# Per-engine ordering of the step plan: a lag table for each engine in place of one shared order

A Trainium2 kernel in raw Bass, reviewed for correctness before it was run.

## The reference

~~~python
import numpy as np
import jax
import jax.numpy as jnp
def _softmax(x, axis=-1):
    return jax.nn.softmax(x, axis=axis)
def _gelu(x):
    return jax.nn.gelu(x, approximate=True)
def _silu(x):
    return jax.nn.silu(x)
def _sigmoid(x):
    return jax.nn.sigmoid(x)
def _layernorm(x, axis=-1, eps=1e-05):
    m = jnp.mean(x, axis=axis, keepdims=True)
    v = jnp.var(x, axis=axis, keepdims=True)
    return (x - m) / jnp.sqrt(v + eps)
def _scatter_add(tgt, idx, src, axis=0):
    return tgt.at[idx].add(src)
def _segment_sum(src, seg, n):
    return jax.ops.segment_sum(src, seg, n)
kernel_name = 'mk_xattn_ffn_d1_seqx_r4_939086'
def setup_inputs(seed: int=0):
    np.random.seed(seed)
    _w = jnp.asarray
    def _rec_inputs():
        import jax
        import jax.numpy as jnp
        _rk = jax.random.key(seed)
        x = -0.0002928 + 1 * jax.random.normal(jax.random.fold_in(_rk, 1), (16, 128, 256), jnp.float32)
        _lenS = 128 - jax.random.randint(jax.random.fold_in(_rk, 7), (16,), 0, max(1, 128 // 4) + 1, jnp.int32)
        _lenS2 = 128 - jax.random.randint(jax.random.fold_in(_rk, 8), (16,), 0, max(1, 128 // 4) + 1, jnp.int32)
        _ctx_1024P = jax.random.normal(jax.random.fold_in(_rk, 11), (16, 16, 256), jnp.float32)
        _ctx_1024c = jax.random.dirichlet(jax.random.fold_in(_rk, 511), 0.3 * jnp.ones((16,), jnp.float32), (16, 128))
        _ctx_1024t = jnp.einsum('bsk,bkd->bsd', _ctx_1024c, _ctx_1024P)
        _ctx_1024t = _ctx_1024t * jax.lax.rsqrt(jnp.mean(jnp.square(_ctx_1024t)) + 1e-12) * 0.953939
        ctx_1024 = -1.39393e-06 + 0.999914 * (_ctx_1024t + 0.3 * jax.random.normal(jax.random.fold_in(_rk, 611), (16, 128, 256), jnp.float32))
        return (x, ctx_1024)
    x, ctx_1024 = _rec_inputs()
    def _L0_xattn_setup():
        import jax, jax.numpy as jnp
        import numpy as np
        D_MODEL = 256
        N_HEAD = 16
        D_HEAD = D_MODEL // N_HEAD
        key = jax.random.key(seed)
        ks = jax.random.split(key, 6)
        B, L, M = (2, 512, 512)
        q = jax.random.normal(ks[0], (B, L, D_MODEL), dtype=jnp.float32)
        kv = jax.random.normal(ks[1], (B, L, D_MODEL), dtype=jnp.float32)
        mem = jax.random.normal(ks[2], (B, M, D_MODEL), dtype=jnp.float32)
        s = 1.0 / np.sqrt(D_MODEL)
        w_q = jax.random.normal(ks[3], (D_MODEL, D_MODEL), dtype=jnp.float32) * s
        w_kv = jax.random.normal(ks[4], (D_MODEL, 2 * D_HEAD), dtype=jnp.float32) * s
        w_concat = jax.random.normal(ks[5], (D_MODEL, D_MODEL), dtype=jnp.float32) * s
        return {'q': q, 'kv': kv, 'mem': mem, 'w_q': w_q, 'w_kv': w_kv, 'w_concat': w_concat}
    _L0_xattn_all = _L0_xattn_setup()
    _L0_xattn_in = {k: v for k, v in _L0_xattn_all.items() if k in ('w_q', 'w_kv', 'w_concat')}
    del _L0_xattn_all
    def _L0_ffn_setup():
        import math
        import jax, jax.numpy as jnp
        import numpy as np
        HIDDEN = 256
        INTER = 1024
        EXPERTS = 8
        B, T = (4, 512)
        EPS = 1e-12
        CAP_FACTOR = 1.0
        MIN_CAP = 4
        def layer_norm(x, g, b, eps=EPS):
            m = jnp.mean(x, axis=-1, keepdims=True)
            v = jnp.var(x, axis=-1, keepdims=True)
            return (x - m) * jax.lax.rsqrt(v + eps) * g + b
        def top1_gate(x, wg, capacity):
            logits = x @ wg
            gates = jax.nn.softmax(logits, axis=-1)
            E = wg.shape[-1]
            idx = jnp.argmax(gates, axis=-1)
            mask1 = jax.nn.one_hot(idx, E, dtype=gates.dtype)
            locations = jnp.cumsum(mask1, axis=0) - mask1
            mask1 = mask1 * (locations < capacity).astype(gates.dtype)
            gates1_s = jnp.sum(gates * mask1, axis=-1)
            loc_s = jnp.sum(locations * mask1, axis=-1).astype(jnp.int32)
            loc_oh = jax.nn.one_hot(loc_s, capacity, dtype=gates.dtype)
            combine = gates1_s[:, None, None] * mask1[:, :, None] * loc_oh[:, None, :]
            dispatch = jax.lax.stop_gradient((combine > 0).astype(x.dtype))
            return (combine, dispatch)
        key = jax.random.key(seed)
        ks = jax.random.split(key, 8)
        s = 0.02
        return {'x': jax.random.normal(ks[0], (B, T, HIDDEN), jnp.float32), 'attn_nw': jnp.ones((HIDDEN,), jnp.float32), 'attn_nb': jnp.zeros((HIDDEN,), jnp.float32), 'wg': jax.random.normal(ks[1], (HIDDEN, EXPERTS), jnp.float32) * s, 'inter_w': jax.random.normal(ks[2], (EXPERTS, HIDDEN, INTER), jnp.float32) * s, 'inter_b': jnp.zeros((EXPERTS, INTER), jnp.float32), 'output_w': jax.random.normal(ks[3], (EXPERTS, INTER, HIDDEN), jnp.float32) * s, 'output_b': jnp.zeros((EXPERTS, HIDDEN), jnp.float32), 'res_inter_w': jax.random.normal(ks[4], (HIDDEN, INTER), jnp.float32) * s, 'res_inter_b': jnp.zeros((INTER,), jnp.float32), 'res_output_w': jax.random.normal(ks[5], (INTER, HIDDEN), jnp.float32) * s, 'res_output_b': jnp.zeros((HIDDEN,), jnp.float32), 'res_coef': jax.random.normal(ks[6], (HIDDEN, 2), jnp.float32) * s}
    _L0_ffn_all = _L0_ffn_setup()
    _L0_ffn_in = {k: v for k, v in _L0_ffn_all.items() if k in ('attn_nw', 'attn_nb', 'wg', 'inter_w', 'inter_b', 'output_w', 'output_b', 'res_inter_w', 'res_inter_b', 'res_output_w', 'res_output_b', 'res_coef')}
    del _L0_ffn_all
    return {'x': x, 'ctx_1024': ctx_1024, 'L0_xattn_w_q': _L0_xattn_in['w_q'], 'L0_xattn_w_kv': _L0_xattn_in['w_kv'], 'L0_xattn_w_concat': _L0_xattn_in['w_concat'], 'L0_ffn_attn_nw': _L0_ffn_in['attn_nw'], 'L0_ffn_attn_nb': _L0_ffn_in['attn_nb'], 'L0_ffn_wg': _L0_ffn_in['wg'], 'L0_ffn_inter_w': _L0_ffn_in['inter_w'], 'L0_ffn_inter_b': _L0_ffn_in['inter_b'], 'L0_ffn_output_w': _L0_ffn_in['output_w'], 'L0_ffn_output_b': _L0_ffn_in['output_b'], 'L0_ffn_res_inter_w': _L0_ffn_in['res_inter_w'], 'L0_ffn_res_inter_b': _L0_ffn_in['res_inter_b'], 'L0_ffn_res_output_w': _L0_ffn_in['res_output_w'], 'L0_ffn_res_output_b': _L0_ffn_in['res_output_b'], 'L0_ffn_res_coef': _L0_ffn_in['res_coef']}
def reference(x, ctx_1024, L0_xattn_w_q, L0_xattn_w_kv, L0_xattn_w_concat, L0_ffn_attn_nw, L0_ffn_attn_nb, L0_ffn_wg, L0_ffn_inter_w, L0_ffn_inter_b, L0_ffn_output_w, L0_ffn_output_b, L0_ffn_res_inter_w, L0_ffn_res_inter_b, L0_ffn_res_output_w, L0_ffn_res_output_b, L0_ffn_res_coef):
    import jax
    import jax.numpy as jnp
    def _L0_xattn_ref(q, kv, mem, w_q, w_kv, w_concat):
        import jax, jax.numpy as jnp
        import numpy as np
        D_MODEL = 256
        N_HEAD = 16
        D_HEAD = D_MODEL // N_HEAD
        B, L, D = q.shape
        c = jnp.concatenate([mem, kv], axis=1)
        qh = (q @ w_q).reshape(B, L, N_HEAD, D_HEAD).transpose(0, 2, 1, 3)
        kvp = c @ w_kv
        k, v = (kvp[..., :D_HEAD], kvp[..., D_HEAD:])
        attn_score = jnp.einsum('bhid,bjd->bhij', qh, k) / np.sqrt(D_HEAD)
        attn_prob = jax.nn.softmax(attn_score, axis=-1)
        out = jnp.einsum('bhij,bjd->bhid', attn_prob, v)
        out = out.transpose(0, 2, 1, 3).reshape(B, L, D)
        return out @ w_concat
    def _L0_ffn_ref(x, attn_nw, attn_nb, wg, inter_w, inter_b, output_w, output_b, res_inter_w, res_inter_b, res_output_w, res_output_b, res_coef):
        import math
        import jax, jax.numpy as jnp
        import numpy as np
        HIDDEN = 256
        INTER = 1024
        EXPERTS = 8
        B, T = (4, 512)
        EPS = 1e-12
        CAP_FACTOR = 1.0
        MIN_CAP = 4
        def layer_norm(x, g, b, eps=EPS):
            m = jnp.mean(x, axis=-1, keepdims=True)
            v = jnp.var(x, axis=-1, keepdims=True)
            return (x - m) * jax.lax.rsqrt(v + eps) * g + b
        def top1_gate(x, wg, capacity):
            logits = x @ wg
            gates = jax.nn.softmax(logits, axis=-1)
            E = wg.shape[-1]
            idx = jnp.argmax(gates, axis=-1)
            mask1 = jax.nn.one_hot(idx, E, dtype=gates.dtype)
            locations = jnp.cumsum(mask1, axis=0) - mask1
            mask1 = mask1 * (locations < capacity).astype(gates.dtype)
            gates1_s = jnp.sum(gates * mask1, axis=-1)
            loc_s = jnp.sum(locations * mask1, axis=-1).astype(jnp.int32)
            loc_oh = jax.nn.one_hot(loc_s, capacity, dtype=gates.dtype)
            combine = gates1_s[:, None, None] * mask1[:, :, None] * loc_oh[:, None, :]
            dispatch = jax.lax.stop_gradient((combine > 0).astype(x.dtype))
            return (combine, dispatch)
        Bx, Tx, M = x.shape
        S = Bx * Tx
        E = wg.shape[-1]
        capacity = max(MIN_CAP, math.ceil(S / E * CAP_FACTOR))
        residual = x.reshape(S, M)
        attn_out = layer_norm(residual, attn_nw, attn_nb)
        combine, dispatch = top1_gate(attn_out, wg, capacity)
        dispatched = jnp.einsum('sec,sm->ecm', dispatch, attn_out)
        h = jax.nn.gelu(jnp.einsum('ecm,emi->eci', dispatched, inter_w) + inter_b[:, None, :], approximate=True)
        expert_out = jnp.einsum('eci,eim->ecm', h, output_w) + output_b[:, None, :]
        moe_out = jnp.einsum('sec,ecm->sm', combine, expert_out)
        rh = jax.nn.gelu(attn_out @ res_inter_w + res_inter_b, approximate=True)
        res_mlp_out = rh @ res_output_w + res_output_b
        coef = jax.nn.softmax(attn_out @ res_coef, axis=-1)
        out = res_mlp_out * coef[:, :1] + moe_out * coef[:, 1:]
        out = out + residual
        return out.reshape(Bx, Tx, M)
    x = x + _L0_xattn_ref(_layernorm(x, axis=-1), ctx_1024, ctx_1024, L0_xattn_w_q, L0_xattn_w_kv, L0_xattn_w_concat)
    x = x + _L0_ffn_ref(_layernorm(x, axis=-1), L0_ffn_attn_nw, L0_ffn_attn_nb, L0_ffn_wg, L0_ffn_inter_w, L0_ffn_inter_b, L0_ffn_output_w, L0_ffn_output_b, L0_ffn_res_inter_w, L0_ffn_res_inter_b, L0_ffn_res_output_w, L0_ffn_res_output_b, L0_ffn_res_coef)
    return x
_drawn_inputs = setup_inputs
def setup_inputs(seed=0):
    import zlib
    import numpy as np
    out = dict(_drawn_inputs(seed))
    spreads = {'L0_ffn_attn_nw': (1.0, 0.6),
     'L0_ffn_attn_nb': (0.0, 0.8),
     'L0_ffn_inter_b': (0.0, 0.8),
     'L0_ffn_output_b': (0.0, 0.8),
     'L0_ffn_res_inter_b': (0.0, 0.8),
     'L0_ffn_res_output_b': (0.0, 0.96)}
    factors = {'L0_ffn_wg': 8.0,
     'L0_ffn_inter_w': 8.0,
     'L0_ffn_output_w': 8.0,
     'L0_ffn_res_coef': 6.85,
     'L0_ffn_res_inter_w': 2.911}
    for name, (base, spread) in spreads.items():
        noise = np.random.default_rng([zlib.crc32(name.encode()), seed]).standard_normal(out[name].shape)
        drawn = base * np.exp(spread * noise) if base else spread * noise
        out[name] = jnp.asarray(drawn.astype(out[name].dtype))
    for name, factor in factors.items():
        out[name] = (out[name] * factor).astype(out[name].dtype)
    return out
~~~

## The kernel before

This version passed the check below.

Parts that the change does not touch are left out, as marked.

~~~python
import concourse.bass as bass
from concourse import mybir
from contextlib import ExitStack
def xattn_moe_ffn_kernel(nc, x, ctx, w_q, w_kv, w_c, nw, nb, wg, inter_w, inter_b, output_w, output_b,
                         res_inter_w, res_inter_b, res_output_w, res_output_b, res_coef, out):
    f32 = mybir.dt.float32
    bf16 = mybir.dt.bfloat16
    f16 = mybir.dt.float16
    u32 = mybir.dt.uint32
    ALU = mybir.AluOpType
    ACT = mybir.ActivationFunctionType
    AX = mybir.AxisListType.X
    P = 128
    NBATCH, L, D = x.shape
    S = NBATCH * L
    DH = w_kv.shape[1] // 2
    NH = D // DH
    E, _, F = inter_w.shape
    KC = D // P
    FC = F // P
    T = 2
    UT = T * P
    U = S // UT
    CAP = -(-S // E)
    assert CAP == UT and L == P and KC == 2
    N = U + E
    REP = 6
    KS = REP * DH
    NG = E + 2
    G = 4 * T
    HG = NH // 4
    C2 = FC // 2
    NAO = 3
    NPS = 6
    VW = 3 * DH + 1
    SETS = 4
    SCALE = float(DH) ** -0.5
    ROW = D + 2
    R_RES, R_NW, R_NB = E * FC, E * FC + FC, E * FC + FC + KC
    NVEC = R_NB + KC
# ... lines 41 to 43 left out
    dram_q = nc.dram_tensor("dram_q", [2, REP, P, KC * UT], bf16).ap()
    dram_k = nc.dram_tensor("dram_k", [2, REP, DH, UT], bf16).ap()
    disp = nc.dram_tensor("dispatched", [E * CAP + S, ROW], f32).ap()
    PERIOD = 32.0
    OWN = [0.0, 14.83, 38.9, 67.3]
    while len(OWN) < U + 3:
        OWN.append(OWN[-1] + PERIOD)
    AT0 = {
# ... lines 52 to 56 left out
        "PV": [4.6, 6.47, 8.23, 10.22, 11.82, 14.03, 15.29, 17.85], "o": [6.72, 9.53, 12.45, 15.99], "oT": [18.92],
        "proj": [20.34], "ln2": [22.4], "core": [23.87], "gate": [29.59], "loc": [37.82], "gw": [2.43],
        "bias": [12.71], "up": [18.3, 19.06, 22.25, 25.8],
        "down": [-1.64, -0.04, 0.29, 3.05, 5.91, 6.8, 10.19, 12.71], "kspill": [-35.6],
        "qspill": [-43.69, -43.49, -43.39], "gather": [-35.16, -34.04],
    }
    AT1 = {
        "load": [-99.55], "ln1": [-62.15], "xn": [-50.95], "ctxT": [-42.13], "xT": [-37.91], "kv": [-40.31],
        "q": [-34.66], "qrest": [-40.27], "qmid": [-28.41], "qlast": [-34.73], "vt": [-30.21],
        "A": [-19.69, -17.73, -15.68, -14.01, -13.84, -12.18, -11.91, -11.52], "M": [-10.41, -9.7],
        "B": [-0.63, 1.24, 4.13, 4.57, 7.09, 8.2, 10.89, 12.79],
        "low": [0.72, 2.0, 3.73, 7.82, 9.64, 10.74, 12.14, 13.85],
        "PV": [3.94, 5.82, 7.6, 9.61, 12.75, 13.45, 14.73, 17.31], "o": [6.44, 9.98, 13.29, 17.32], "oT": [18.38],
        "proj": [19.72], "ln2": [21.77], "core": [23.95], "gate": [26.61], "loc": [39.06], "gw": [14.41],
        "bias": [19.65], "up": [15.33, 16.98, 19.62, 23.21],
        "down": [-0.9, 1.35, 1.75, 5.08, 8.54, 10.31, 13.7, 20.67], "kspill": [-40.35],
        "qspill": [-42.52, -35.18, -34.88], "gather": [-34.05, -33.21],
    }
    AT = {
        "load": [-76.7], "ln1": [-54.8], "xn": [-46.67], "ctxT": [-41.9], "xT": [-40.87], "kv": [-40.43],
        "q": [-38.55], "qrest": [-38.13], "qmid": [-37.44], "qlast": [-37.75], "vt": [-34.97],
        "A": [-16.17, -16.03, -13.98, -13.7, -12.14, -10.48, -10.21, -9.82], "M": [-14.6, -8.02],
        "B": [-0.63, 1.24, 3.97, 4.13, 7.09, 8.2, 10.89, 12.79],
        "low": [-0.08, 0.18, 3.63, 7.8, 9.64, 10.74, 12.14, 13.57],
        "PV": [4.11, 5.98, 7.74, 9.73, 12.42, 13.54, 14.8, 17.36], "o": [4.91, 9.92, 13.48, 16.76], "oT": [18.72],
        "proj": [21.09], "ln2": [21.42], "core": [23.76], "gate": [30.12], "loc": [39.86], "gw": [17.25],
        "bias": [23.76], "up": [17.62, 19.37, 22.16, 25.97],
        "down": [-0.9, 1.07, 1.42, 4.34, 7.37, 8.31, 11.9, 14.56], "kspill": [-35.16],
        "qspill": [-39.35, -37.87, -37.05], "gather": [-31.09, -28.45],
    }
    EARLY = 0.01
    LOADS = {
        "late": [-70.79], "vec": [-39.4], "zero": [-46.04, -45.13, -6.03, -0.66],
        "weights": [0.5, 14.17, 14.73, 27.03, 27.11],
    }
    HALVES = [T] + [1] * (U - 1)
    EXPERT = {
        "period": 17.22, "up": [-2.35, 2.53, 4.67, 9.02],
        "down": [17.14, 18.77, 20.43, 21.32, 23.56, 25.83, 26.3, 28.47], "ein": [9.47], "first": [-3.51],
    }
    steps = []
    def add(time, *step):
        steps.append((time, len(steps), step))
    add(-200, "small")
    add(LOADS["late"][0], "late")
    add(LOADS["vec"][0], "vec")
    for u in range(U):
        at = (AT0, AT1, AT)[min(u, 2)]
        for kind in ("load", "ln1", "xn", "ctxT", "xT", "kv", "q", "qrest", "qmid", "qlast", "vt", "oT", "proj", "ln2",
                     "core", "gate", "loc"):
            if kind != "load" or u >= 2:
                add(OWN[u] + at[kind][0], kind, u)
        free = OWN[u - 2] + 14.6 if u >= 2 else -100
        add(max(OWN[u] + at["kspill"][0], free), "kspill", u)
        for i, phase in enumerate(at["qspill"]):
            add(max(OWN[u] + phase, free + 0.1 * (i + 1)), "qspill", u, i)
        for i in range(T):
            add(max(OWN[u] + at["gather"][i], free + 0.5 + 0.1 * i), "gather", u, i)
        for i in range(T - HALVES[u], T):
            add(OWN[u] + at["M"][i], "M", u, i + HALVES[u] - T)
        for kind in ("A", "B", "low", "PV", "o"):
            for i, phase in enumerate(at[kind]):
                add(OWN[u] + phase, kind, u, i)
        weighed = max(OWN[u + 1] + at["gw"][0] if u + 1 < U else 0, OWN[u] + at["loc"][0] + 0.1)
        add(weighed, "gw", u)
        add(max(OWN[u + 1] + at["bias"][0], weighed + 0.1), "bias", u)
        for c, phase in enumerate(at["up"]):
            add(OWN[u + 1] + phase, "up", u, c)
        for i, phase in enumerate(at["down"]):
            t, q = divmod(i, 4)
            add(OWN[u + 1] + PERIOD + (phase if u >= 2 else at["down"][4 * t] + EARLY * q), "down", u, t, q)
    for b in range(E // 2):
        add(LOADS["zero"][b], "zero", b)
    for e, (own, phase) in enumerate(zip((0, 3, 4, U - 1, U - 1), LOADS["weights"])):
        add(OWN[own] + phase, "wload", e - 1)
    for e in range(E):
        own = OWN[U + 1] + EXPERT["period"] * (e + 1)
        add(OWN[U + 1] + EXPERT["first"][0] if e == 0 else own - EXPERT["ein"][0], "ein", e)
        for c, phase in enumerate(EXPERT["up"]):
            add(own + phase, "up", U + e, c)
        for i, phase in enumerate(EXPERT["down"]):
            add(own + phase, "down", U + e, i // 4, i % 4)
        if e + SETS < E:
            add(own + EXPERT["period"] + 12.5, "wload", e + SETS)
    add(1e6, "end")
    plan = [step for _, _, step in sorted(steps)]
    with ExitStack() as ex:
        def sb(name, shape, dt, stack=ex):
            return stack.enter_context(nc.sbuf_tensor(name, shape, dt))
        ident = sb("ident", [P, P], f32)
        tri = sb("tri", [P, P], bf16)
        ones = sb("ones", [P, P], bf16)
        past = sb("past", [P, NBATCH], f32)
        tokid = sb("tokid", [P, NBATCH], f32)
        desc = sb("desc", [P, T, E], f32)
        zrow = sb("zrow", [P, 2 * T, ROW], f32)
        mhalf = sb("mhalf", [P, T, 2], f32)
        vrow = sb("vrow", [NVEC, P], f32)
        vecT = sb("vecT", [P, NVEC], f32)
        resb = sb("resb", [P, D], f32)
        rbias = sb("rbias", [P, D], f32)
        xs = sb("xs", [P, NBATCH, D], f32)
        stats = sb("stats", [P, NBATCH, 6], f32)
        mv1 = sb("mv1", [P, NBATCH, 2], f32)
# ... lines 161 to 168 left out
        slot = sb("slot", [P, NBATCH], u32)
        core = sb("core", [P, 2, T, ROW], f32)
        ao = sb("ao", [P, NAO, KC, UT], f32)
        h = sb("h", [P, 2, FC, UT], f32)
# ... lines 173 to 237 left out
        mbank = [ex.enter_context(nc.psum_tensor(f"mbank{i}", [P, 512], f32)) for i in range(2)]
        sbank = [ex.enter_context(nc.psum_tensor(f"sbank{i}", [P, 512], f32)) for i in range(2)]
        ubank = [ex.enter_context(nc.psum_tensor(f"ubank{i}", [P, 2, UT], f32)) for i in range(2)]
        pbank = [ex.enter_context(nc.psum_tensor(f"pbank{i}", [P, NH // 2, 64], f32)) for i in range(2)]
        sems = {}
        def sem(name):
            if name not in sems:
                sems[name] = ex.enter_context(nc.semaphore(name))
            return sems[name]
        RING = {"m": mbank, "s": sbank, "u": ubank, "p": pbank}
        FREED = {
            "vec": ("vec_ready", lambda: 1),
            "ctxT": ("ctx_copied", lambda u: u + 1), "xT": ("x_copied", lambda u: u + 1),
            "q": ("q_resid", lambda u: u + 1), "kv": ("kv_copied", lambda u: u + 1),
            "vt": ("v_resid", lambda u: u + 1), "M": ("m_split", lambda u, i: max_steps(u, i) + 1),
            "oT": ("oT_copied", lambda u: u + 1), "proj": ("x1_ready", lambda u: u + 1),
            "cT": ("ao_ready", lambda n: n + 1), "lg": ("gate_read", lambda u: u + 1),
            "loc": ("loc_read", lambda u: u + 1), "down": ("down_read", lambda n, t: T * n + t + 1),
            "A": ("a_read", lambda u, g: G * u + g + 1), "B": ("b_exp", lambda u, g: G * u + g + 1),
            "up": ("gelu_done", lambda n, c: 2 * (C2 * n + c + 1)),
            "PV": ("o_summed", lambda u, b: G // 2 * u + b + 1),
        }
        def uses(kind, *k):
            if kind == "vec":
                return [("m", "vec")]
            if kind in ("ctxT", "xT", "q", "kv", "vt", "M", "oT", "proj", "loc"):
                return [("m", kind) + k]
            if kind == "core":
                return [("m", "cT") + k]
            if kind == "ein":
                return [("m", "cT", U + k[0])]
            if kind == "gate":
                return [("m", "lg") + k]
            if kind == "down":
                return [("m", "down") + k[:2]] if k[2] == 0 else []
            if kind in ("A", "B"):
                return [("s", kind) + k]
            if kind == "up":
                return [("u", "up") + k]
            if kind == "PV":
                return [("p", "PV", k[0], k[1] // 2)] if k[1] % 2 == 0 else []
            return []
        place, before_it, held = {}, {}, {ring: [] for ring in RING}
        for step in plan:
            for ring, *key in uses(*step):
                key, line = tuple(key), held[ring]
                place[key] = RING[ring][len(line) % 2]
                before_it[key] = line[-2] if len(line) >= 2 else None
                line.append(key)
        def maxed(u):
            return 2 * 16 * sum(HALVES[v] == 1 for v in range(u % 2, u + 1, 2))
        block = ex.enter_context(nc.Block())
        @block.sync
        def _(sp):
            def small():
                sp.dma_start(xs[:, 0:T, :], x_v[0]).then_inc(sem("x_in0"), 16)
                sp.dma_start(ctxs[:, 0, :, :], ctx_v[0]).then_inc(sem("ctx_in0"), 16)
                sp.wait_ge(sem("wkv_zero"), 1)
                for part in range(2):
                    sp.dma_start(wkv[:, :, 32 * part:32 * part + DH],
                                 w_kv[:, part * DH:(part + 1) * DH].rearrange("(k p) n -> p k n", p=P))\
                      .then_inc(sem("wkv_in"), 16)
                sp.dma_start(wq_raw[:, :, :], w_q.rearrange("(k p) n -> p k n", p=P)).then_inc(sem("wq_in"), 16)
                sp.dma_start(xs[:, T:2 * T, :], x_v[1]).then_inc(sem("x_in1"), 16)
                sp.dma_start(ctxs[:, 1, :, :], ctx_v[1]).then_inc(sem("ctx_in1"), 16)
            def late():
                sp.dma_start(vrow[0:R_RES, :], inter_b.rearrange("e (c p) -> (e c) p", p=P)).then_inc(sem("vec_in"), 16)
                sp.dma_start(vrow[R_RES:R_NW, :], res_inter_b.rearrange("(c p) -> c p", p=P))\
# ... lines 306 to 312 left out
                sp.dma_start(resb[:, :], res_output_b.partition_broadcast(P)).then_inc(sem("resb_in"), 16)
            def zero(b):
                if b == 0:
                    sp.wait_ge(sem("zrow_ready"), 3)
                sp.dma_start(disp[b * 2 * CAP:(b + 1) * 2 * CAP, :].rearrange("(t p) d -> p t d", p=P),
                             zrow[:, :, :]).then_inc(sem("disp_zero"), 16)
                if b + 1 == E // 2:
                    sp.dma_start(out[S:S + 2 * CAP, :].rearrange("(t p) d -> p t d", p=P), zrow[:, :, 0:D])\
                      .then_inc(sem("acc_out"), 16)
            def load(u):
                sp.wait_ge(sem("ln1_var"), u - 1)
                sp.dma_start(xs[:, T * u:T * u + T, :], x_v[u]).then_inc(sem(f"x_in{u % 2}"), 16)
                sp.wait_ge(sem("ctxT_done"), u - 1)
                sp.dma_start(ctxs[:, u % 2, :, :], ctx_v[u]).then_inc(sem(f"ctx_in{u % 2}"), 16)
            def wload(e):
                if e == 2:
                    sp.wait_ge(sem("x1_ready"), U)
# ... lines 330 to 347 left out
            def q_spill(u, i):
# ... lines 349 to 353 left out
                sp.dma_start(dram_q[r, row:row + times].rearrange("a p c -> p a c"),
                             qpart[:, r, i, :, :, :].rearrange("p t m x -> p (t m x)").unsqueeze(1)
                             .broadcast_to([P, times, T * KC * P])).then_inc(sem(f"q_spill{r}"), 16)
            def gather(u, i):
                r = u % 2
                if i == 0:
# ... lines 360 to 374 left out
                    else:
                        sp.dma_start(row[:, i, :, :], nmax[0:NH, max_steps(u, i) % 2, part, :])\
                          .then_inc(sem(f"half_max{i}"), 16)
            def expert_in(e):
                if e == 0:
                    for r in range(2):
                        sp.wait_ge(sem(f"disp_in{r}"), 16 * T * U // 2)
                sp.dma_start(drow[:, e, :, :], disp[e * CAP:(e + 1) * CAP, :].rearrange("(t p) d -> p t d", p=P))\
                  .then_inc(sem(f"drow_in{e}"), 16)
                sp.dma_start(outb[:, e, :], output_b[e].partition_broadcast(P)).then_inc(sem(f"outb_in{e}"), 16)
            def down(n, t, q):
                if n < U and q == 3:
                    sp.wait_ge(sem("down_read"), T * n + t + 1)
                    sp.dma_start(out_v[T * n + t], xs[:, T * n + t, :]).then_inc(sem("acc_out"), 16)
            def end():
                sp.wait_ge(sem("acc_out"), 16 * (NBATCH + 1))
            calls = {"small": small, "late": late, "zero": zero, "load": load, "wload": wload, "kspill": k_spill, "qspill": q_spill, "gather": gather, "M": maxima, "ein": expert_in,
                     "down": down, "end": end}
            for step in plan:
                if step[0] in calls:
                    calls[step[0]](*step[1:])
        @block.gpsimd
        def _(pool):
            done = [0]
            def own(ins):
                done[0] += 1
                ins.then_inc(sem("pool_step"), 1)
                pool.wait_ge(sem("pool_step"), done[0])
            def small():
                own(pool.memset(ident[:, :], 0.0))
                pool.affine_select(out=ident[:, :], in_=ident[:, :], compare_op=ALU.not_equal, fill=1.0, base=0,
                                   pattern=[[-1, P]], channel_multiplier=1).then_inc(sem("ident_ready"), 1)
                own(pool.memset(mhalf[:, :, :], -0.5))
                own(pool.memset(tri[:, :], 1.0))
                pool.affine_select(out=tri[:, :], in_=tri[:, :], compare_op=ALU.is_gt, fill=0.0, base=0,
                                   pattern=[[1, P]], channel_multiplier=-1).then_inc(sem("route_const"), 1)
                pool.memset(ones[:, :], 1.0).then_inc(sem("route_const"), 1)
# ... lines 412 to 421 left out
                pool.memset(zrow[:, :, D + 1], 0.0).then_inc(sem("zrow_ready"), 1)
            def ln1(u):
                c = slice(T * u, T * u + T)
                pool.wait_ge(sem("ln1_var"), u + 1)
# ... lines 426 to 445 left out
            def q_last(u):
# ... lines 447 to 449 left out
                pool.tensor_tensor(qpart[:, u % 2, 2, :, :, :], qres[:, :, :, :], qpart[:, u % 2, 1, :, :, :], ALU.subtract)\
                    .then_inc(sem("q_parts"), 1)
            def ln2(u):
                c = slice(T * u, T * u + T)
                pool.wait_ge(sem("ln2_var"), u + 1)
# ... lines 455 to 464 left out
            def scatter(u):
# ... lines 466 to 473 left out
                own(pool.tensor_tensor(core[:, u % 2, :, D + 1], gw[:, :], gwk[:, :], ALU.mult))
                pool.tensor_copy(core[:, u % 2, :, D], tokid[:, i:i + T]).then_inc(sem("slot_ready"), 1)
                pool.wait_ge(sem("slot_ready"), u + 1)
                if u == 0:
                    pool.wait_ge(sem("disp_zero"), 16 * (E // 2))
                for t in range(T):
                    i = T * u + t
                    pool.indirect_dma_start(out=disp[:, :], in_=core[:, u % 2, t, :], in_offset=None,
                                            out_offset=bass.IndirectOffsetOnAxis(ap=slot[:, i:i + 1], axis=0))\
                        .then_inc(sem(f"disp_in{u % 2}"), 16)
            def bias(u):
                if u == 0:
                    pool.wait_ge(sem("resb_in"), 16)
                for i in range(T * u, T * u + T):
                    own(pool.tensor_scalar(rbias[:, :], resb[:, :], coef0[:, i:i + 1], None, ALU.mult))
                    pool.tensor_tensor(xs[:, i, :], xs[:, i, :], rbias[:, :], ALU.add).then_inc(sem("xs_ready"), 1)
                    pool.wait_ge(sem("xs_ready"), i + 1)
            def down(n, t, q):
                e = n - U
                if e < 0 or q < 3:
                    return
                if e == 0 and t == 0:
                    pool.wait_ge(sem("acc_out"), 16 * (NBATCH + 1))
                if e >= 1:
                    pool.wait_ge(sem(f"y_out{t}"), 16 * e)
                pool.wait_ge(sem("rowid_ready"), e + 1)
                pool.wait_ge(sem("y_ready"), T * e + t + 1)
                pool.indirect_dma_start(out=out[:, :], in_=yrow[:, e % 2, t, :], in_offset=None, compute_op=ALU.add,
                                        out_offset=bass.IndirectOffsetOnAxis(ap=rowid[:, e, t:t + 1], axis=0))\
                    .then_inc(sem(f"y_out{t}"), 16)
            def end():
                for t in range(T):
                    pool.wait_ge(sem(f"y_out{t}"), 16 * E)
            calls = {"small": small, "ln1": ln1, "xn": norm_x, "kv": k_parts, "qlast": q_last, "ln2": ln2, "core": residual,
                     "gw": scatter, "bias": bias, "down": down, "end": end}
            for step in plan:
                if step[0] in calls:
                    calls[step[0]](*step[1:])
        @block.tensor
        def _(pe):
            def claim(*key):
                earlier = before_it[key]
                if earlier is not None:
                    name, count = FREED[earlier[0]]
                    pe.wait_ge(sem(name), count(*earlier[1:]))
                return place[key]
            def transposes(dst, src, done):
                for kc in range(KC):
                    for t in range(T):
                        o = kc * UT + t * P
                        last = nc.tensor.transpose(dst[:, o:o + P], src[:, t, kc * P:(kc + 1) * P], ident[:, :])
                last.then_inc(sem(done), 1)
            def product(dst, w, v):
                for kc in range(len(w)):
                    last = nc.tensor.matmul(dst, w[kc], v[kc], start=(kc == 0), stop=(kc == len(w) - 1))
                return last
            def chunks(a, cols=slice(None)):
                return [a[:, kc, cols] for kc in range(KC)]
            def vectors():
                pe.wait_ge(sem("ident_ready"), 1)
# ... lines 534 to 540 left out
            def tr_x(u):
                pe.wait_ge(sem("xn_ready"), u + 1)
                transposes(claim("xT", u), xn, "xT_done")
            def kv(u):
                if u == 0:
                    pe.wait_ge(sem("wkv_in"), 32)
                b = claim("kv", u)
                pe.wait_ge(sem("ctx_copied"), u + 1)
                product(b[0:64, 0:UT], chunks(wkv), chunks(ctxT)).then_inc(sem("kv_done"), 1)
            def q(u):
                if u == 0:
# ... lines 552 to 556 left out
                last.then_inc(sem("q_done"), 1)
            def vt(u):
                b = claim("vt", u)
                pe.wait_ge(sem("kv_copied"), u + 1)
# ... lines 561 to 594 left out
            def weigh(u, g):
# ... lines 596 to 607 left out
                last.then_inc(sem("pv_done"), 1)
            def oT(u):
                b = claim("oT", u)
                pe.wait_ge(sem("o_ready"), G // 2 * (u + 1))
                transposes(b, o_rows, "oT_done")
            def proj(u):
                if u == 0:
                    pe.wait_ge(sem("wc_in"), 16)
# ... lines 616 to 624 left out
            def lg(u):
# ... lines 626 to 632 left out
                last.then_inc(sem("lg_done"), 1)
            def loc(u):
                b = claim("loc", u)
                if u == 0:
# ... lines 637 to 642 left out
                last.then_inc(sem("loc_done"), 1)
            def ein(e):
                b = claim("cT", U + e)
                pe.wait_ge(sem(f"drow_in{e}"), 16)
                transposes(b, drow[:, e, :, 0:D], "cT_done")
            def up(n, c):
                w1 = weights(n)[0]
                if c == 0:
# ... lines 651 to 653 left out
                    if n >= U:
                        e = n - U
                        pe.wait_ge(sem(f"we_in{e % SETS}"), 32 * (e // SETS + 1))
                b = claim("up", n, c)
                for j in range(2):
                    f = 2 * c + j
                    last = product(b[:, j, :], chunks(w1, slice(f * P, (f + 1) * P)), chunks(ao[:, n % NAO, :, :]))
                last.then_inc(sem("up_done"), 1)
            def down(n, t, q):
                w2 = weights(n)[1]
                if q == 0:
                    claim("down", n, t)
                    pe.wait_ge(sem("gelu_done"), FC * (n + 1))
                b = place["down", n, t]
                for f in (2 * q, 2 * q + 1):
                    last = nc.tensor.matmul(b[:, 0:D], h[:, n % 2, f, t * P:(t + 1) * P], w2[:, f, :],
                                            start=(f == 0), stop=(f == FC - 1))
                if q == 3:
                    last.then_inc(sem("down_done"), 1)
            calls = {"vec": vectors, "ctxT": tr_ctx, "xT": tr_x, "kv": kv, "q": q, "vt": vt, "A": score_max,
                     "M": max_rows, "B": scores_T, "PV": weigh, "oT": oT, "proj": proj, "core": cT, "gate": lg,
                     "loc": loc, "ein": ein, "up": up, "down": down}
            for step in plan:
                if step[0] in calls:
                    calls[step[0]](*step[1:])
        @block.scalar
        def _(act):
            def copy(dst, src, scale=1.0):
                return nc.scalar.activation(dst, src, ACT.Copy, scale=scale)
            def small():
                act.wait_ge(sem("wq_in"), 16)
                for kc in range(KC):
                    copy(wq[:, kc, :].rearrange("p (m d h) -> p m d h", m=KC, d=DH),
                         wq_raw[:, kc, :].rearrange("p (h m d) -> p m d h", m=KC, d=DH)).then_inc(sem("wq_ready"), 1)
            def ctx_copy(u):
                act.wait_ge(sem("ctxT_done"), u + 1)
                if u >= 1:
                    act.wait_ge(sem("kv_done"), u)
                copy(ctxT[:, :, :], two(place["ctxT", u])).then_inc(sem("ctx_copied"), 1)
            def x_copy(u):
                act.wait_ge(sem("xT_done"), u + 1)
                if u >= 1:
                    act.wait_ge(sem("q_done"), u)
                copy(xT[:, :, :], two(place["xT", u])).then_inc(sem("x_copied"), 1)
            def kv_copy(u):
                act.wait_ge(sem("kv_done"), u + 1)
                if u >= 1:
                    act.wait_ge(sem("k_parts"), u)
                    act.wait_ge(sem("v_done"), u)
                copy(kv32[:, :], place["kv", u][0:64, 0:UT]).then_inc(sem("kv_copied"), 1)
            def q_first(u):
                act.wait_ge(sem("q_done"), u + 1)
                if u >= 2:
                    act.wait_ge(sem(f"q_spill{u % 2}"), 3 * 16 * (u // 2))
                copy(qpart[:, u % 2, 0, :, :, :], by_batch(place["q", u])).then_inc(sem("q_hi"), 1)
            def q_second(u):
                act.wait_ge(sem("q_resid"), u + 1)
                copy(qpart[:, u % 2, 1, :, :, :], qres[:, :, :, :]).then_inc(sem("q_mid"), 1)
            def max_rows(u, i):
# ... lines 713 to 719 left out
                if n >= 4:
                    act.wait_ge(sem(f"m_in{(u - 2) % 2}"), maxed(u - 2))
                copy(nmax[0:rows, n % 2, 0, :], place["M", u, i][0:rows, 0:P], -1.0).then_inc(sem("m_hi"), 1)
            def scores_T(u, g):
                k = G * u + g
# ... lines 725 to 731 left out
                nc.scalar.activation(p32[:, k % 2, :, :], scores, ACT.Exp, scale=SCALE).then_inc(sem("b_exp"), 1)
            def oT(u):
                act.wait_ge(sem("oT_done"), u + 1)
                if u >= 1:
                    act.wait_ge(sem("proj_done"), u)
                copy(oT_s[:, :, :], two(place["oT", u])).then_inc(sem("oT_copied"), 1)
            def affine(n):
                act.wait_ge(sem("cT_done"), n + 1)
# ... lines 740 to 744 left out
                for kc in range(KC):
                    ins = nc.scalar.activation(ao[:, n % NAO, kc, :], place["cT", n][:, kc * UT:(kc + 1) * UT],
                                               ACT.Identity, bias=vecT[:, R_NB + kc:R_NB + kc + 1],
                                               scale=vecT[:, R_NW + kc:R_NW + kc + 1])
                ins.then_inc(sem("ao_ready"), 1)
            def gate_exp(u):
                act.wait_ge(sem("gate_read"), u + 1)
                if u >= 1:
                    act.wait_ge(sem("slot_ready"), u)
                nc.scalar.activation(ge[:, :, :], gd[:, u % 2, :, :], ACT.Exp).then_inc(sem("gate_exp"), 1)
            def up(n, c):
                i = C2 * n + c
                act.wait_ge(sem("up_done"), i + 1)
                if n >= 2 and c == 0:
                    act.wait_ge(sem("down_done"), T * (n - 1))
                for j in range(2):
                    f = 2 * c + j
                    col = (R_RES if n < U else (n - U) * FC) + f
                    nc.scalar.activation(h[:, n % 2, f, :], place["up", n, c][:, j, :], ACT.Gelu_apprx_tanh,
                                         bias=vecT[:, col:col + 1]).then_inc(sem("gelu_done"), 1)
            calls = {"small": small, "ctxT": ctx_copy, "xT": x_copy, "kv": kv_copy, "q": q_first, "qmid": q_second, "M": max_rows, "B": scores_T,
                     "oT": oT, "core": affine, "ein": lambda e: affine(U + e), "gw": gate_exp, "up": up}
            for step in plan:
                if step[0] in calls:
                    calls[step[0]](*step[1:])
        @block.vector
        def _(dve):
            V = nc.vector
            done = [0]
            def own(ins):
                done[0] += 1
                ins.then_inc(sem("dve_step"), 1)
                return done[0]
            def after(n):
                dve.wait_ge(sem("dve_step"), n)
            def small():
                V.memset(wkv[:, :, DH:32], 0.0)
                V.memset(wkv[:, :, 32 + DH:64], 0.0).then_inc(sem("wkv_zero"), 1)
                own(V.memset(vparts[:, :, :, 3 * DH:VW], 1.0))
                own(V.memset(kstack[KS:KS + 2, :, :], 1.0))
            def vectors():
                dve.wait_ge(sem("vec_done"), 1)
                V.tensor_copy(vecT[:, :], place["vec",][:, 0:NVEC]).then_inc(sem("vec_ready"), 1)
            def norm_stats(mv, u):
                for i in range(T * u, T * u + T):
# ... lines 790 to 793 left out
                after(n)
            def ln1(u):
                c = slice(T * u, T * u + T)
                dve.wait_ge(sem(f"x_in{u % 2}"), 16 * (u // 2 + 1))
# ... lines 798 to 816 left out
            def q_last(u):
# ... lines 818 to 820 left out
                V.tensor_tensor(qpart[:, u % 2, 2, :, :, :], qres[:, :, :, :], qpart[:, u % 2, 1, :, :, :], ALU.subtract)\
                    .then_inc(sem("q_parts"), 1)
            def vt(u):
                dve.wait_ge(sem("v_done"), u + 1)
                if u >= 3:
# ... lines 826 to 854 left out
            def o(u, b):
# ... lines 856 to 863 left out
                V.tensor_tensor(o_rows[:, t, r * P:(r + 1) * P].rearrange("p (h d) -> p h d", d=DH),
                                o_sum[:, r, :, :], o_rec[:, r, :].unsqueeze(2).broadcast_to([P, NH // 2, DH]), ALU.mult)\
                    .then_inc(sem("o_ready"), 1)
            def proj(u):
                c = slice(T * u, T * u + T)
                dve.wait_ge(sem("proj_done"), u + 1)
                V.tensor_tensor(xs[:, c, :], xs[:, c, :], place["proj", u][:, :].rearrange("p (t d) -> p t d", t=T),
                                ALU.add).then_inc(sem("x1_ready"), 1)
            def ln2(u):
                c = slice(T * u, T * u + T)
                dve.wait_ge(sem("x1_ready"), u + 1)
# ... lines 875 to 878 left out
            def normed(u):
# ... lines 880 to 886 left out
                ins.then_inc(sem("core_ready"), 1)
            def gate(u):
                if u == 0:
                    dve.wait_ge(sem("route_const"), 5)
# ... lines 891 to 933 left out
            def rowids(e):
                dve.wait_ge(sem(f"drow_in{e}"), 16)
                V.tensor_copy(rowid[:, e, :], drow[:, e, :, D]).then_inc(sem("rowid_ready"), 1)
            def down(n, t, q):
                if q < 3:
                    return
                dve.wait_ge(sem("down_done"), T * n + t + 1)
                b = place["down", n, t][:, 0:D]
                if n < U:
                    i = T * n + t
                    dve.wait_ge(sem("coef_ready"), n + 1)
                    dve.wait_ge(sem("xs_ready"), i + 1)
                    V.scalar_tensor_tensor(out=xs[:, i, :], in0=b, scalar=coef0[:, i:i + 1], in1=xs[:, i, :],
                                           op0=ALU.mult, op1=ALU.add).then_inc(sem("down_read"), 1)
                else:
                    e = n - U
                    if t == 0:
                        dve.wait_ge(sem(f"outb_in{e}"), 16)
                    V.tensor_tensor(ytmp[:, t, :], b, outb[:, e, :], ALU.add).then_inc(sem("down_read"), 1)
                    dve.wait_ge(sem("down_read"), T * n + t + 1)
                    if e >= 2:
                        dve.wait_ge(sem(f"y_out{t}"), 16 * (e - 1))
                    V.tensor_scalar(yrow[:, e % 2, t, :], ytmp[:, t, :], drow[:, e, t, D + 1:ROW], None, ALU.mult)\
                        .then_inc(sem("y_ready"), 1)
            calls = {"small": small, "vec": vectors, "ln1": ln1, "xn": norm_x, "qrest": q_rest, "qlast": q_last, "vt": vt, "A": score_max, "M": max_rows, "low": low_part, "o": o,
                     "proj": proj, "ln2": ln2, "core": normed, "gate": gate, "loc": place_rows, "gw": gate_weight,
                     "ein": rowids, "down": down}
            for step in plan:
                if step[0] in calls:
                    calls[step[0]](*step[1:])
_INS = ['x', 'ctx_1024', 'L0_xattn_w_q', 'L0_xattn_w_kv', 'L0_xattn_w_concat', 'L0_ffn_attn_nw', 'L0_ffn_attn_nb',
        'L0_ffn_wg', 'L0_ffn_inter_w', 'L0_ffn_inter_b', 'L0_ffn_output_w', 'L0_ffn_output_b', 'L0_ffn_res_inter_w',
        'L0_ffn_res_inter_b', 'L0_ffn_res_output_w', 'L0_ffn_res_output_b', 'L0_ffn_res_coef']
def kernel(**inputs):
    import numpy as _np
    import concourse.bacc as _bacc
    from concourse import mybir as _mybir
    from concourse.bass_utils import run_bass_kernel_spmd as _run
    nc = _bacc.Bacc("TRN2", target_bir_lowering=False, num_devices=1)
    arrays, args = {}, []
    for name in _INS:
        a = _np.ascontiguousarray(inputs[name])
        arrays[f"in_{name}"] = a
        args.append(nc.dram_tensor(f"in_{name}", a.shape, _mybir.dt.from_np(a.dtype), kind="ExternalInput").ap())
    nb, l, d = inputs['x'].shape
    args.append(nc.dram_tensor("out_rows", (nb * l + 512, d), _mybir.dt.float32, kind="ExternalOutput").ap())
    xattn_moe_ffn_kernel(nc, *args)
    r = _run(nc, [arrays], core_ids=[0])
    return r.results[0]["out_rows"][:nb * l].reshape(nb, l, d)
~~~

## The change

Until now all five instruction streams walked one list of steps sorted by planned time. The change gives each engine a table of lags per step kind, and `order(lag)` sorts the same steps by planned time plus that engine's lag. A producer can then issue its part of a step early, while the consumer puts other ready work ahead of it. The PSUM rings are laid out from the TensorE order, so that each claim still names the tenant that came before it there.

~~~diff
--- before.py
+++ after.py
@@ -84,8 +84,29 @@
         "down": [-0.9, 1.07, 1.42, 4.34, 7.37, 8.31, 11.9, 14.56], "kspill": [-35.16],
         "qspill": [-39.35, -37.87, -37.05], "gather": [-31.09, -28.45],
     }
     EARLY = 0.01
+    LAG_PE = {
+        "core": [2.5], "gate": [0.5], "loc": [0.5], "A": [0.0], "B": [0.0], "PV": [0.0], "up": [0.0], "down": [0.0],
+        "oT": [0.3], "proj": [0.5], "M": [0.3], "q": [0.0], "kv": [0.0], "vt": [0.3], "xT": [0.3], "ctxT": [0.0],
+        "ein": [0.0],
+    }
+    LAG_ACT = {
+        "core": [3.0], "gw": [0.0], "B": [0.5], "up": [0.5], "oT": [0.5], "M": [0.5], "q": [0.5], "kv": [0.5],
+        "xT": [0.5], "ctxT": [0.5], "qmid": [0.0], "ein": [0.3],
+    }
+    LAG_DVE = {
+        "core": [0.0], "gate": [1.0], "loc": [1.0], "A": [0.2], "gw": [0.3], "low": [0.0], "o": [0.0], "proj": [1.0],
+        "M": [0.6], "vt": [0.5], "ln1": [0.0], "ln2": [1.0], "down": [0.5], "ein": [0.0], "qrest": [0.0],
+    }
+    LAG_POOL = {
+        "core": [0.5], "gw": [0.5], "kv": [0.5], "ln1": [0.3], "ln2": [1.5], "xn": [0.0], "bias": [0.0], "down": [0.5],
+        "qlast": [0.0],
+    }
+    LAG_SP = {
+        "load": [0.0], "kspill": [0.0], "qspill": [0.0], "gather": [0.0], "M": [0.8], "wload": [0.0], "ein": [0.0],
+        "down": [0.6], "zero": [0.0], "late": [0.0],
+    }
     LOADS = {
         "late": [-70.79], "vec": [-39.4], "zero": [-46.04, -45.13, -6.03, -0.66],
         "weights": [0.5, 14.17, 14.73, 27.03, 27.11],
     }
@@ -138,9 +159,10 @@
             add(own + phase, "down", U + e, i // 4, i % 4)
         if e + SETS < E:
             add(own + EXPERT["period"] + 12.5, "wload", e + SETS)
     add(1e6, "end")
-    plan = [step for _, _, step in sorted(steps)]
+    def order(lag):
+        return [step for _, _, step in sorted((place + lag.get(step[0], [0.0])[0], n, step) for place, n, step in steps)]
     with ExitStack() as ex:
         def sb(name, shape, dt, stack=ex):
             return stack.enter_context(nc.sbuf_tensor(name, shape, dt))
         ident = sb("ident", [P, P], f32)
@@ -277,9 +299,9 @@
             if kind == "PV":
                 return [("p", "PV", k[0], k[1] // 2)] if k[1] % 2 == 0 else []
             return []
         place, before_it, held = {}, {}, {ring: [] for ring in RING}
-        for step in plan:
+        for step in order(LAG_PE):
             for ring, *key in uses(*step):
                 key, line = tuple(key), held[ring]
                 place[key] = RING[ring][len(line) % 2]
                 before_it[key] = line[-2] if len(line) >= 2 else None
@@ -389,9 +411,9 @@
             def end():
                 sp.wait_ge(sem("acc_out"), 16 * (NBATCH + 1))
             calls = {"small": small, "late": late, "zero": zero, "load": load, "wload": wload, "kspill": k_spill, "qspill": q_spill, "gather": gather, "M": maxima, "ein": expert_in,
                      "down": down, "end": end}
-            for step in plan:
+            for step in order(LAG_SP):
                 if step[0] in calls:
                     calls[step[0]](*step[1:])
         @block.gpsimd
         def _(pool):
@@ -505,9 +527,9 @@
                 for t in range(T):
                     pool.wait_ge(sem(f"y_out{t}"), 16 * E)
             calls = {"small": small, "ln1": ln1, "xn": norm_x, "kv": k_parts, "qlast": q_last, "ln2": ln2, "core": residual,
                      "gw": scatter, "bias": bias, "down": down, "end": end}
-            for step in plan:
+            for step in order(LAG_POOL):
                 if step[0] in calls:
                     calls[step[0]](*step[1:])
         @block.tensor
         def _(pe):
@@ -672,9 +694,9 @@
                     last.then_inc(sem("down_done"), 1)
             calls = {"vec": vectors, "ctxT": tr_ctx, "xT": tr_x, "kv": kv, "q": q, "vt": vt, "A": score_max,
                      "M": max_rows, "B": scores_T, "PV": weigh, "oT": oT, "proj": proj, "core": cT, "gate": lg,
                      "loc": loc, "ein": ein, "up": up, "down": down}
-            for step in plan:
+            for step in order(LAG_PE):
                 if step[0] in calls:
                     calls[step[0]](*step[1:])
         @block.scalar
         def _(act):
@@ -763,9 +785,9 @@
                     nc.scalar.activation(h[:, n % 2, f, :], place["up", n, c][:, j, :], ACT.Gelu_apprx_tanh,
                                          bias=vecT[:, col:col + 1]).then_inc(sem("gelu_done"), 1)
             calls = {"small": small, "ctxT": ctx_copy, "xT": x_copy, "kv": kv_copy, "q": q_first, "qmid": q_second, "M": max_rows, "B": scores_T,
                      "oT": oT, "core": affine, "ein": lambda e: affine(U + e), "gw": gate_exp, "up": up}
-            for step in plan:
+            for step in order(LAG_ACT):
                 if step[0] in calls:
                     calls[step[0]](*step[1:])
         @block.vector
         def _(dve):
@@ -957,9 +979,9 @@
                         .then_inc(sem("y_ready"), 1)
             calls = {"small": small, "vec": vectors, "ln1": ln1, "xn": norm_x, "qrest": q_rest, "qlast": q_last, "vt": vt, "A": score_max, "M": max_rows, "low": low_part, "o": o,
                      "proj": proj, "ln2": ln2, "core": normed, "gate": gate, "loc": place_rows, "gw": gate_weight,
                      "ein": rowids, "down": down}
-            for step in plan:
+            for step in order(LAG_DVE):
                 if step[0] in calls:
                     calls[step[0]](*step[1:])
 _INS = ['x', 'ctx_1024', 'L0_xattn_w_q', 'L0_xattn_w_kv', 'L0_xattn_w_concat', 'L0_ffn_attn_nw', 'L0_ffn_attn_nb',
         'L0_ffn_wg', 'L0_ffn_inter_w', 'L0_ffn_inter_b', 'L0_ffn_output_w', 'L0_ffn_output_b', 'L0_ffn_res_inter_w',
~~~

## The check

The check is the build for the chip, then a run in the instruction-level simulator with its race detector on. The run must end, and the outputs must be finite and agree with the reference within bounds. The ways it can end:

A. it passes
B. a data race: two accesses to the same memory (SBUF, PSUM or DRAM) that nothing orders, a PSUM bank conflict among them
C. a semaphore race: a wait that different increments can meet, or an increment or clear that is not ordered with a wait and can change what the wait sees
D. deadlock or hang: instructions wait on each other for ever, whether the build finds the cycle, the simulator stops, or the run times out
E. NaN or inf turns up in an output or on the way
F. wrong values: finite, but they differ from the reference by more than the check allows
G. a read of memory that was never written or still holds another tile's data, or an access out of bounds
H. the build refuses the kernel: no space, an operand or instruction that the hardware rules do not allow, or a check of the builder such as low-precision accumulation
I. the chip stops the program with an error

## The review, before the run

**What kept its order.** A lag is constant per kind, so steps of one kind never change places and cumulative counts such as `T * n + t + 1` keep their meaning. `core` and `ein` share `cT_done` and `ao_ready`. The last `core` is planned at 195.3 + 23.76 = 219.06 and the first `ein` at 255.79, so lags of at most 3 cannot cross them.

**PSUM rings.** `place` and `before_it` use `order(LAG_PE)`, the order TensorE runs. Rings `s`, `u` and `p` hold kinds with lag 0 and are unchanged. In ring `m`, a bank held from `down` q=0 to q=3 tolerates only one other claim.
- In steady state, t=0 spans -0.9 to 4.34 with no claim inside. t=1 spans 7.37 to 14.56 with only `loc`, at 8.36.
- `core` moves from 23.76 to 26.26, behind `M` and `q`. Its claim waits for `m_split`, which VectorE reaches at 24.58. No cycle results.
- In units 0 and 1 the four quarters are 0.01 apart, so nothing falls between them.

**Steady-state streams.**
- VectorE now runs A5 and A6 before `proj`, and TensorE's A5 and A6 need nothing from that step.
- ScalarE runs `core` after `qmid`, still ahead of `gate` on TensorE.
- SP runs `M` after the first `qspill`, and `q` does not need that `M`.
- The Pool's `ln2` at 22.92 still precedes VectorE's `core` at 23.76.

**Pairs whose order was itself the synchronisation.** The margins for `gw` and `bias` in the plan are only 0.1: `OWN[u] + at["loc"][0] + 0.1` for `gw`, and `weighed + 0.1` for `bias`. The new lags exceed both.

*bias against gw on the Pool, unit 0.*
- `weighed` = max(14.83 + 2.43, 37.82 + 0.1) = 37.92.
- `bias` = max(14.83 + 12.71, 38.02) = 38.02.
- `LAG_POOL` gives `gw` 0.5 and `bias` 0.0, so `scatter(0)` sorts at 38.42 and `bias(0)` at 38.02. They have swapped.
- `bias` is shown whole. Its only input wait is `pool.wait_ge(sem("resb_in"), 16)` for u == 0. It then reads `coef0[:, i:i + 1]` with no wait on `coef_ready`.
- The old version must have been covered by `scatter(0)` just before it, through a wait or by producing the value. Nothing now makes this read wait for the coefficient write.
- ScalarE's `gate_exp(0)` is planned at 37.92 and VectorE's gate weight at 38.22. The Pool has little to do between about 30 and 38, so the read probably comes first and takes unwritten bytes.
- Later units are safe: unit 1 has `gw` 54.49 against `bias` 58.55, and steady units have 17.75 against 23.76.

*gw against loc on VectorE, units 0, 1 and 7.* Lags are `gw` 0.3 and `loc` 1.0. Unit 0 gives 38.22 against 38.82, and unit 1 gives 54.29 against 54.89, so `gate_weight` now precedes `place_rows`. If the scatter takes the gate weight's semaphore as cover for `slot`, its indirect DMA races. If `gate_weight` waits for `place_rows`, VectorE waits on itself. The bodies are not shown.

**Possible earlier hang.** On ScalarE `qmid(2)` stays at 1.46 while B moves by 0.5. If unit 0's second B was near 1.24 and its `low` sits before `qrest(2)` at 0.77, as in `AT`, a cycle closes. Unit 0's phases are not shown.

**Shapes, dtypes, numerics.** No operand's shape or dtype and no instruction changes, so the build has nothing new to refuse.

**Least trusted place:** `bias(0)` ahead of `scatter(0)` on the Pool, an access to `coef0` with no wait on `coef_ready`. The unwritten read could surface as an uninitialised read before any race is named.

A 3%, B 52%, C 2%, D 22%, E 11%, F 2%, G 7%, H 1%, I 0%.

Forecast: B

## The result

The version read memory that it had not written, or went out of bounds.

~~~text
RuntimeError: Attempt to read data for sbuf tensor coef0 (id: 28) accessed memory that's uninitialized
~~~

## The repair

A later version passed the same check. Against the failing version:

~~~diff
--- before.py
+++ after.py
@@ -93,19 +93,19 @@
     LAG_ACT = {
         "core": [3.0], "gw": [0.0], "B": [0.5], "up": [0.5], "oT": [0.5], "M": [0.5], "q": [0.5], "kv": [0.5],
         "xT": [0.5], "ctxT": [0.5], "qmid": [0.0], "ein": [0.3],
     }
     LAG_DVE = {
         "core": [0.0], "gate": [1.0], "loc": [1.0], "A": [0.2], "gw": [0.3], "low": [0.0], "o": [0.0], "proj": [1.0],
         "M": [0.6], "vt": [0.5], "ln1": [0.0], "ln2": [1.0], "down": [0.5], "ein": [0.0], "qrest": [0.0],
     }
     LAG_POOL = {
-        "core": [0.5], "gw": [0.5], "kv": [0.5], "ln1": [0.3], "ln2": [1.5], "xn": [0.0], "bias": [0.0], "down": [0.5],
+        "core": [0.5], "gw": [0.5], "kv": [0.5], "ln1": [0.3], "ln2": [1.5], "xn": [0.0], "bias": [0.6], "down": [0.5],
         "qlast": [0.0],
     }
     LAG_SP = {
         "load": [0.0], "kspill": [0.0], "qspill": [0.0], "gather": [0.0], "M": [0.8], "wload": [0.0], "ein": [0.0],
         "down": [0.6], "zero": [0.0], "late": [0.0],
     }
     LOADS = {
         "late": [-70.79], "vec": [-39.4], "zero": [-46.04, -45.13, -6.03, -0.66],
         "weights": [0.5, 14.17, 14.73, 27.03, 27.11],
~~~

## Why

**The fault.** `bias` has no wait of its own for the coefficients. Its only input wait is `pool.wait_ge(sem("resb_in"), 16)`, at u == 0. It then runs `own(pool.tensor_scalar(rbias[:, :], resb[:, :], coef0[:, i:i + 1], None, ALU.mult))`. By contrast, VectorE's `down` runs `dve.wait_ge(sem("coef_ready"), n + 1)` before it uses `coef0`. What protected `bias` was its place in the Pool's stream.

The lag table moved that place for unit 0. The planned times are:
- `weighed` = max(14.83 + 2.43, 0 + 37.82 + 0.1) = 37.92.
- `bias(0)` = max(14.83 + 12.71, 37.92 + 0.1) = 38.02.
- `ln2(1)` = 14.83 + 21.77 = 36.60.

| Version | Pool order |
|---|---|
| before | `ln2(1)` 36.60, `scatter(0)` 37.92, `bias(0)` 38.02 |
| failing | `bias(0)` 38.02, `ln2(1)` 38.10, `scatter(0)` 38.42 |
| repaired | `ln2(1)` 38.10, `scatter(0)` 38.42, `bias(0)` 38.62 |

`LAG_POOL` gave "gw" 0.5 and "bias" 0.0, and the margin between them was 0.1. The step that relied on coming second came first.

**Why the message names unwritten memory.** `bias(u)` uses columns `T * u` and `T * u + 1` of `coef0`, so each unit has its own columns. A read before unit 0's write finds bytes that no earlier unit wrote. The simulator reported exactly that: "accessed memory that's uninitialized" for `coef0`.

Other units keep the order in the failing version. Unit 1 has `scatter` at 54.49 and `bias` at 58.55. Unit 2 has 85.05 and 91.06.

**The repair.** One number changes: "bias" in `LAG_POOL` goes from 0.0 to 0.6, so `bias(0)` sorts at 38.62. The order of the three Pool steps is again that of the first version. The run then passes with the race detector on.

This is a cure for these tables, since it restores the order of these steps under which the check passed. It remains fragile: the margin is 0.2 of planned time, and `bias` still waits on no semaphore for `coef0`. A wait on `coef_ready` at the head of `bias`, on top of the repaired order, would state the dependence (not run). Such a wait in the failing order could hang if `coef_ready` comes from `scatter`.

**What has nothing to do with it.** `LAG_PE`, `LAG_ACT`, `LAG_DVE` and `LAG_SP` are the same in the passing version. So the VectorE swap of "gw" (0.3) before "loc" (1.0), the delayed ScalarE B steps and the ring layout from `order(LAG_PE)` did not fail this check.

**Not settled.** The code that writes `coef0` is not printed, nor is the first part of `scatter`. The message names no instruction; that the read is `bias(0)` rests on the order above and on the one-number repair. The repair puts `bias(0)` behind both `ln2(1)` and `scatter(0)`, so it does not separate the two. `scatter(0)` is the likelier cover, because it works on the gate weights, which follow the ScalarE exponential planned at 37.92, while VectorE's `ln2(1)` is planned at 37.60.

## On a chip

Yes, by the code: nothing shown makes `bias(0)` wait for `coef0`, so a chip could multiply `resb` by whatever SBUF held and add the result into `xs`, giving wrong rows for unit 0 with no error. The Trainium skill's "Trainium Architecture — The Big Picture" says engines run in parallel and synchronise only through semaphores; if another engine writes `coef0`, the outcome depends on timing, and if the Pool itself writes it in `scatter`, the early read misses the write. No chip run is shown.

## The review in hindsight

The review named the cause but chose another letter. The deciding step was to set the 0.1 margin between `weighed` and `bias` against the new lags, find `scatter(0)` at 38.42 and `bias(0)` at 38.02, and then see that `bias` has no wait on `coef_ready`. The repair changes exactly that number.

The letter went wrong at the end. The review wrote that "the read probably comes first and takes unwritten bytes", and still gave B 52% and G 7%. The code settles more than that: `coef0[:, i:i + 1]` is indexed by the global tile number, so every unit has fresh columns and a read that comes too early finds unwritten bytes, not an older unit's values. By its own timing argument, G deserved most of B's share.

The swap was also told incompletely. `ln2(1)`, at 36.60 + 1.5 = 38.10, moved behind `bias(0)` as well, so "covered by `scatter(0)` just before it" was one of two possible covers.

The hang suspicion around `qmid(2)` and the VectorE "gw" against "loc" suspicion were marked as resting on lines that are not printed. The passing version keeps both orders, so neither fails the check.

## What to carry to other kernels

When a change reorders the steps of an in-order engine stream, list for each moved step the inputs it reads without a wait, since its old place may have been the only synchronisation. Compare the difference between the lags of any two steps on one engine with the planned margin between them: here a difference of 0.5 crossed the 0.1 margin between `gw` and `bias`, in unit 0 only, so the first trips need their own arithmetic. To forecast how an early read shows up, ask whether the buffer is reused or has a fresh column per trip; in the simulator, a read that comes before the first write of a fresh column is an unwritten read.
